# A change to a kernel

A Trainium2 kernel in Tile for eight cores. Each change is traced through the code before it is run; then its result is given, and at the end why.

## The inputs

From the reference program:

~~~python
kernel_name = 'mk_adj_preln_d2_adj_r2_7979e3'
~~~

The reference program's inputs, by name, type and shape, before any split over the cores:

~~~text
x: bfloat16 [16, 512, 384]
adj: bfloat16 [16, 512, 512]
L0_gnn_W_left: bfloat16 [2, 384, 384]
L0_gnn_W_right: bfloat16 [2, 384, 384]
L0_gnn_W_lin: bfloat16 [2, 384, 384]
L0_gnn_b_lin: bfloat16 [2, 384]
L0_gnn_ln_a: bfloat16 [2, 384]
L0_gnn_ln_b: bfloat16 [2, 384]
L1_gnn_W_left: bfloat16 [384, 384]
L1_gnn_b_left: bfloat16 [384]
L1_gnn_W_self: bfloat16 [384, 384]
L1_gnn_b_self: bfloat16 [384]
L1_gnn_W_right: bfloat16 [384, 384]
L1_gnn_b_right: bfloat16 [384]
L1_gnn_gamma: bfloat16 [384]
L1_gnn_beta: bfloat16 [384]
~~~

## The kernel

This version passes the check below.

~~~python
import contextlib
import concourse.bass as bass
import concourse.tile as tile
from concourse import mybir
from concourse.libnrt import PhysicalAddress, get_dma_mask_from_physical, logical_to_physical_core_id
F32 = mybir.dt.float32
BF16 = mybir.dt.bfloat16
U16 = mybir.dt.uint16
U32 = mybir.dt.uint32
ALU = mybir.AluOpType
ACT = mybir.ActivationFunctionType
AX = mybir.AxisListType
ET = mybir.EngineType
P = 128
S = 512
H = 384
NB = 2
IB = S // P
WARM = 13
START = ([[0], [1], [2], [3]], [[0, 1], [2, 3]])
HB = H // P
SCALE = 1.0 / float(H) ** 0.5
CORES = ("core_a", "core_b", "hbm")
def input_shard_spec():
    return {"x": (CORES, None, None), "adj": (CORES, None, None)}
ENGINES = ("pe", "act", "dve", "pool", "link", "store")
LAT_FROM = {"pe": 200, "act": 160, "dve": 150, "pool": 110, "link": 0, "store": 0, "dma": 0, None: 0}
class V:
    def __init__(self, pool, shape, dt, name, tag=None, bufs=None):
        self.args = (pool, shape, dt, name, tag, bufs)
        self.tag = tag
        self.t = None
        self.left = 0
        self.live = False
    def __call__(self):
        if self.t is None:
            pool, shape, dt, name, tag, bufs = self.args
            kw = {} if tag is None else {"tag": tag}
            if bufs is not None:
                kw["bufs"] = bufs
            self.t = pool.tile(shape, dt, name=name, **kw)
        return self.t
    def __getitem__(self, idx):
        return self()[idx]
class Op:
    __slots__ = ("seq", "alts", "deps", "users", "bonus", "vs", "eng", "start", "end", "rank", "nleft", "skip", "fn", "name", "grp")
class Sched:
    def __init__(self, caps):
        self.ops = []
        self.writer = {}
        self.readers = {}
        self.caps = caps
        self.bonus = 0
        self.grp = None
    def add(self, name, alts, r=(), w=(), at=None, skip=None):
        op = Op()
        op.seq, op.alts, op.name, op.skip = len(self.ops), alts, name, skip
        op.bonus, op.eng, op.start, op.grp = self.bonus, None, None, self.grp
        op.end = at
        deps, vs = {}, {}
        for k in r:
            if k in self.writer:
                deps[self.writer[k].seq] = self.writer[k]
        for k in w:
            if k in self.writer:
                deps[self.writer[k].seq] = self.writer[k]
            for q in self.readers.get(k, ()):
                deps[q.seq] = q
        for k in r:
            self.readers.setdefault(k, []).append(op)
        for k in w:
            self.writer[k] = op
            self.readers[k] = []
        for k in list(r) + list(w):
            v = k[0] if isinstance(k, tuple) else k
            if isinstance(v, V) and v.tag is not None:
                vs[id(v)] = v
        op.deps = [d for q, d in deps.items() if q != op.seq]
        op.vs = list(vs.values())
        op.users = []
        for d in op.deps:
            d.users.append(op)
        self.ops.append(op)
        return op
    def run(self, noise=lambda op: 0.0):
        ops = self.ops
        for op in ops:
            if op.alts:
                op.eng = op.start = op.end = None
            for v in op.vs:
                v.left, v.live = 0, False
        for op in ops:
            for v in op.vs:
                v.left += 1
        for op in reversed(ops):
            dur = op.alts[0][1] if op.alts else 0
            lat = LAT_FROM[op.alts[0][0]] if op.alts else 0
            op.rank = dur + max((u.rank - u.bonus + lat for u in op.users), default=0) + op.bonus
            op.nleft = len(op.deps)
        for op in ops:
            op.rank += noise(op)
        free = {e: 0.0 for e in ENGINES}
        live = {}
        frees = []
        pool = []
        order = []
        done = 0
        def ready_at(op, eng):
            t = 0.0
            for d in op.deps:
                lat = LAT_FROM[d.eng]
                if d.eng == eng:
                    lat = {"pe": 0, "act": 90, "dve": 125, "pool": 60}.get(eng, 0)
                t = max(t, d.end + lat)
            return t
        def finish(op):
            nonlocal done
            stack = [op]
            while stack:
                o = stack.pop()
                done += 1
                for v in o.vs:
                    v.left -= 1
                    if v.left == 0 and v.live:
                        frees.append((o.end, v.tag))
                for u in o.users:
                    u.nleft -= 1
                    if u.nleft == 0:
                        if u.skip is not None and u.skip():
                            u.end = max(d.end for d in u.deps)
                            u.eng = u.deps[0].eng
                            stack.append(u)
                        else:
                            pool.append((u, {a[0]: ready_at(u, a[0]) for a in u.alts}))
        for op in ops:
            if not op.alts:
                op.eng = "dma"
        for op in ops:
            if not op.alts:
                finish(op)
            elif not op.deps:
                pool.append((op, {a[0]: 0.0 for a in op.alts}))
        running = []
        t = 0.0
        total = len(ops)
        while done < total:
            for op in [o for o in running if o.end <= t]:
                running.remove(op)
                finish(op)
            for f in [f for f in frees if f[0] <= t]:
                frees.remove(f)
                live[f[1]] -= 1
            progress = True
            while progress:
                progress = False
                for e in ENGINES:
                    if free[e] > t:
                        continue
                    best = None
                    for op, ra in pool:
                        if e not in ra or ra[e] > t or (best is not None and op.rank <= best.rank):
                            continue
                        need = {}
                        for v in op.vs:
                            if not v.live:
                                need[v.tag] = need.get(v.tag, 0) + 1
                        if any(live.get(g, 0) + n > self.caps[g] for g, n in need.items()):
                            continue
                        if len(op.alts) > 1:
                            mine = t + next(a[1] for a in op.alts if a[0] == e)
                            worse = False
                            for a in op.alts:
                                if a[0] != e:
                                    back = sum(min(x[1] for x in o.alts if x[0] == a[0]) for o, rb in pool
                                               if a[0] in rb and rb[a[0]] <= t and o.rank > op.rank)
                                    if max(free[a[0]], t, ra[a[0]]) + back + a[1] < mine:
                                        worse = True
                            if worse:
                                continue
                        best = op
                    if best is None:
                        continue
                    alt = next(a for a in best.alts if a[0] == e)
                    dur = alt[1]
                    if e == "pe":
                        dur *= 0.82 if t < 10000 else 1.0
                    best.eng, best.start, best.end, best.fn = e, t, t + dur, alt[2]
                    free[e] = best.end
                    for v in best.vs:
                        if not v.live:
                            v.live = True
                            live[v.tag] = live.get(v.tag, 0) + 1
                    pool[:] = [x for x in pool if x[0] is not best]
                    running.append(best)
                    order.append(best)
                    progress = True
            nxt = [o.end for o in running] + [f[0] for f in frees] + [x for _, ra in pool for x in ra.values()] + list(free.values())
            nxt = [x for x in nxt if x > t]
            if not nxt:
                if done >= total:
                    break
                raise RuntimeError("schedule stuck at " + ", ".join(o.name for o, _ in pool))
            t = min(nxt)
        order.sort(key=lambda o: (o.start, o.seq))
        return order
KIND = {'T': -4502, 'bna': 49, 'd': 320, 'dT': 4518, 'hrelu': 3186, 'load': 2549, 'max': 1984, 'pmc': -6366, 'pp': 1143, 'rc': -1840, 'sel': 291, 'sq': 4135, 'u': -633, 'udev': 1664, 've': -9797, 'xadd': -2724, 'z': 2141, 'zs': 1578}
STAGE = {(0, 1): 12470, (1, 1): 2629, (2, 0): -10149, (2, 1): -6441}
def pe_ns(*cols):
    return sum(c / 1.95 + 2.0 for c in cols)
def kernel(tc, ins, outs):
    nc = tc.nc
    out = outs[0]
    with contextlib.ExitStack() as st:
        cst = st.enter_context(tc.tile_pool(name="cst", bufs=1))
        wk = st.enter_context(tc.tile_pool(name="wk", bufs=2))
        sm = st.enter_context(tc.tile_pool(name="sm", bufs=8))
        ps = st.enter_context(tc.tile_pool(name="ps", bufs=8, space=bass.MemoryType.PSUM))
        NP = NB * IB
        land = [cst.tile([P, 7, H], BF16, name=f"land{k}") for k in range(NP)]
        cc = st.enter_context(tc.collective(replica_groups=[list(range(8))], shared_outs=[t[:] for t in land], sems=NP + 1))
        caps = {"bank": 8, "hT": 4, "hv0": 2, "hv1": 2, "hv2": 2, "ud": 2, "t": 4, "e": 4, "a": 8, "z": 6, "t1": 3, "t2": 3,
                "T3": 8, "hb": 3, "junk": 2}
        sch = Sched(caps)
        add = sch.add
        def W(shape, name, tag, dt=BF16):
            return V(wk, shape, dt, name, tag, caps[tag])
        def bank(shape, dt, name):
            return V(ps, shape, dt, name, "bank")
        def small(n, name):
            return V(sm, [P, n], F32, name, None, 12)
        ones = cst.tile([P, P], BF16, name="ones")
        nc.vector.memset(ones[:], 1.0)
        mhalf = cst.tile([P, 2], F32, name="mhalf")
        nc.vector.memset(mhalf[:], -0.5)
        half = cst.tile([P, 1], F32, name="half")
        nc.vector.memset(half[:], 0.5)
        one1 = cst.tile([P, 1], BF16, name="one1")
        nc.vector.memset(one1[:], 1.0)
        ab = cst.tile([P, P], BF16, name="ab")
        nc.gpsimd.memset(ab[:], 0.0)
        warm = cst.tile([P, S], BF16, name="warm")
        nc.vector.memset(warm[:], 0.0)
        wps = ps.tile([P, S], F32, name="wps", tag="bank")
        for _ in range(WARM):
            nc.tensor.matmul(wps[:], lhsT=warm[:, 0:P], rhs=warm[:], start=True, stop=True)
        clock = [1.3]
        def arrive(key, nbytes):
            clock[0] += nbytes / 330e3
            add("load", [], w=[key], at=(clock[0] + 0.95) * 1e3)
        def load(t, src, key, nbytes):
            nc.sync.dma_start(out=t, in_=src)
            arrive(key, nbytes)
        def load_x(b):
            t = cst.tile([P, IB, H], BF16, name=f"x{b}")
            for hf in range(2):
                load(t[:, 2 * hf:2 * hf + 2, :], ins["x"][b, 2 * hf * P:(2 * hf + 2) * P].rearrange("(i p) h -> p i h", p=P), ("x", b, hf), 196608)
            return t
        def load_adj(b):
            t = cst.tile([P, IB, S], BF16, name=f"adj{b}")
            load(t[:], ins["adj"][b].rearrange("(i p) j -> p i j", p=P), ("adj", b), 524288)
            return t
        def load_w(ap, name):
            t = cst.tile([P, HB, H], BF16, name=name)
            load(t[:], ap.rearrange("(o p) h -> p o h", p=P), name, 294912)
            return t
        def load_row(ap, name):
            t = cst.tile([P, H], BF16, name=name)
            load(t[:], ap.unsqueeze(0).broadcast_to([P, H]), name, 98304)
            return t
        xs = [None] * NB
        adj = [None] * NB
        Wl, Wr, Wn = [None] * 2, [None] * 2, [None] * 2
        blin = [None] * 2
        xs[0] = load_x(0)
        adj[0] = load_adj(0)
        Wr[0] = load_w(ins["L0_gnn_W_right"][0], "wr0")
        Wl[0] = load_w(ins["L0_gnn_W_left"][0], "wl0")
        xs[1] = load_x(1)
        Wn[0] = load_w(ins["L0_gnn_W_lin"][0], "wn0")
        blin[0] = load_row(ins["L0_gnn_b_lin"][0], "blin0")
        nc.sync.dma_start(out=ab[0:HB, :], in_=ins["L0_gnn_ln_a"][0].rearrange("(k p) -> k p", p=P))
        nc.sync.dma_start(out=ab[HB:2 * HB, :], in_=ins["L0_gnn_ln_b"][0].rearrange("(k p) -> k p", p=P))
        arrive("ab", 16384)
        adj[1] = load_adj(1)
        Wr[1] = load_w(ins["L0_gnn_W_right"][1], "wr1")
        Wl[1] = load_w(ins["L0_gnn_W_left"][1], "wl1")
        Wn[1] = load_w(ins["L0_gnn_W_lin"][1], "wn1")
        blin[1] = load_row(ins["L0_gnn_b_lin"][1], "blin1")
        b1 = load_row(ins["L0_gnn_ln_b"][1], "b1")
        a1 = load_row(ins["L0_gnn_ln_a"][1], "a1")
        Wv = [load_w(ins[f"L1_gnn_W_{n}"], f"wv{q}") for q, n in enumerate(("left", "self", "right"))]
        bv = [load_row(ins[f"L1_gnn_b_{n}"][:], f"bv{q}") for q, n in enumerate(("left", "self", "right"))]
        gam = load_row(ins["L1_gnn_gamma"][:], "gam")
        bet = load_row(ins["L1_gnn_beta"][:], "bet")
        m3 = cst.tile([P, 3, P], BF16, name="m3")
        nc.gpsimd.affine_select(out=m3[:, 1, :], in_=ones[:], pattern=[[-1, P]], compare_op=ALU.is_equal, fill=0.0, base=0, channel_multiplier=1)
        nc.gpsimd.affine_select(out=m3[:, 2, :], in_=ones[:], pattern=[[1, P]], compare_op=ALU.is_gt, fill=0.0, base=0, channel_multiplier=-1)
        nc.gpsimd.affine_select(out=m3[:, 0, :], in_=ones[:], pattern=[[-1, P]], compare_op=ALU.is_gt, fill=0.0, base=0, channel_multiplier=1)
        ident = m3[:, 1, :]
        mlt = m3[:, 2, :]
        mlt32 = cst.tile([P, P], U32, name="mlt32")
        nc.vector.tensor_copy(out=mlt32[:], in_=mlt)
        xb = [cst.tile([P, IB, H], BF16, name=f"xb{b}") for b in range(NB)]
        x1b = [cst.tile([P, IB, H], BF16, name=f"x1b{b}") for b in range(NB)]
        adjT = [cst.tile([P, IB, S], BF16, name=f"adjT{b}") for b in range(NB)]
        Pm = [cst.tile([P, IB, S], BF16, name=f"pm{b}") for b in range(NB)]
        WnT = [cst.tile([P, HB, H], BF16, name=f"wnT{l}") for l in range(2)]
        WvT = [cst.tile([P, HB, H], BF16, name=f"wvT{n}") for n in range(3)]
        lnc = cst.tile([P, 2 * HB], F32, name="lnc")
        nb1 = cst.tile([P, H], BF16, name="nb1")
        nbet = cst.tile([P, H], BF16, name="nbet")
        def pe(name, cols, fn, r, w):
            add(name, [("pe", pe_ns(*cols), fn)], r, w)
        def tt(name, o, a, b, op, r, w, n=H, pool=True):
            def f(eng):
                return lambda: eng.tensor_tensor(out=o(), in0=a(), in1=b(), op=op)
            alts = [("dve", 67 + n / 1.92, f(nc.vector))]
            if pool:
                alts.append(("pool", 100 + 2 * n, f(nc.gpsimd)))
            add(name, alts, r, w)
        def copy_evac(name, o, a, n, r, w, dve2x=False):
            add(name, [("act", 53 + n / 1.2, lambda: nc.scalar.copy(out=o(), in_=a())),
                       ("dve", 68 + n / (1.92 if dve2x else 0.96), lambda: nc.vector.tensor_copy(out=o(), in_=a()))], r, w)
        def ln_block_stats(src, key, i, mv, q):
            s6 = small(6, "s6")
            add("bn", [("dve", 470, lambda: nc.vector.bn_stats(out=s6[:], in_=src[:, i, :]))], [key], [s6])
            add("bna", [("dve", 76, lambda: nc.vector.bn_aggr(out=mv()[:, 2 * q:2 * q + 2], in_=s6[:]))], [s6], [(mv, q)])
        def ln_norm(src, keys, idx):
            n = len(idx)
            mv = small(2 * n, "mv")
            for q, i in enumerate(idx):
                ln_block_stats(src, keys[q], i, mv, q)
            ve, r = small(n, "ve"), small(n, "r")
            add("ve", [("dve", 70, lambda: nc.vector.tensor_scalar(out=ve[:], in0=mv()[:].rearrange("p (q t) -> p q t", t=2)[:, :, 1], scalar1=1e-5, scalar2=None, op0=ALU.add))],
                [(mv, q) for q in range(n)], [ve])
            add("pow", [("pool", 350 + 157 * n, lambda: nc.gpsimd.tensor_tensor(out=r[:], in0=ve[:], in1=mhalf[:, 0:n], op=ALU.pow))], [ve], [r])
            zz = []
            for q, i in enumerate(idx):
                z = W([P, H], "z", "z")
                add("z", [("dve", 290, lambda z=z, q=q, i=i: nc.vector.tensor_scalar(out=z[:], in0=src[:, i, :], scalar1=mv()[:, 2 * q:2 * q + 1], scalar2=r[:, q:q + 1], op0=ALU.subtract, op1=ALU.mult))],
                    [keys[q], (mv, q), r], [z])
                zz.append(z)
            return zz
        def flip(zz, hT, idx, affine):
            n = len(idx)
            tr = bank([P, HB, n * P], BF16, "tr")
            def f():
                for q in range(n):
                    for k in range(HB):
                        nc.tensor.transpose(out=tr[:, k, q * P:(q + 1) * P], in_=zz[q][:, k * P:(k + 1) * P], identity=ident)
            pe("flip", [P] * (HB * n), f, zz, [tr])
            cs = slice(idx[0] * P, (idx[-1] + 1) * P)
            if affine:
                for k in range(HB):
                    add("hrelu", [("act", 55 + 186 + n * P / 1.2, lambda k=k: nc.scalar.activation(out=hT[:, k, cs], in_=tr[:, k, :], func=ACT.Relu, scale=lnc[:, k:k + 1], bias=lnc[:, HB + k:HB + k + 1]))],
                        [tr, "lnc"], [(hT, k, i) for i in idx])
            else:
                add("hrelu", [("dve", 68 + n * H / 1.92, lambda: nc.vector.tensor_scalar(out=hT[:, :, cs], in0=tr[:], scalar1=0.0, scalar2=None, op0=ALU.max)),
                              ("act", 53 + n * H / 1.2, lambda: nc.scalar.activation(out=hT[:, :, cs], in_=tr[:], func=ACT.Relu))],
                    [tr], [(hT, k, i) for i in idx for k in range(HB)])
        def hkeys(hT, idx=range(IB)):
            return [(hT, k, i) for i in idx for k in range(HB)]
        def centred_wT(w, wkey, t, tkey):
            mp = bank([P, HB], F32, "mp")
            def f():
                for k in range(HB):
                    for o in range(HB):
                        nc.tensor.matmul(mp[:, k:k + 1], lhsT=w[:, o, k * P:(k + 1) * P], rhs=one1[:], start=(o == 0), stop=(o == HB - 1))
            pe("mp", [30] * 9, f, [wkey], [mp])
            mn = small(HB, "mn")
            add("mn", [("dve", 68, lambda: nc.vector.tensor_scalar(out=mn[:], in0=mp[:], scalar1=-1.0 / H, scalar2=None, op0=ALU.mult))], [mp], [mn])
            for k in range(HB):
                p = bank([P, H], BF16, "wtr")
                def f2(k=k, p=p):
                    for o in range(HB):
                        nc.tensor.transpose(out=p[:, o * P:(o + 1) * P], in_=w[:, o, k * P:(k + 1) * P], identity=ident)
                pe("wtr", [P] * HB, f2, [wkey], [p])
                add("wev", [("dve", 325, lambda k=k, p=p: nc.vector.tensor_scalar(out=t[:, k, :], in0=p[:], scalar1=mn[:, k:k + 1], scalar2=None, op0=ALU.add)),
                            ("act", 464, lambda k=k, p=p: nc.scalar.activation(out=t[:, k, :], in_=p[:], func=ACT.Identity, bias=mn[:, k:k + 1]))],
                    [p, mn], [(tkey, k)])
        def centred_row(row, key, name):
            t = row
            junk = W([P, H], "junk", "junk")
            sb = small(1, "sb")
            add("rsum", [("act", 510, lambda: nc.scalar.activation(out=junk[:], in_=row[:], func=ACT.Identity, scale=-1.0 / H, accum_out=sb[:]))], [key], [junk, sb])
            add("rcen", [("dve", 229, lambda: nc.vector.tensor_scalar(out=t[:], in0=row[:], scalar1=sb[:], scalar2=None, op0=ALU.add))], [sb], [key, name])
            return t
        def negated(row, key, t, name):
            add("neg", [("pool", 1132, lambda: nc.gpsimd.tensor_scalar(out=t[:], in0=row[:], scalar1=-1.0, scalar2=None, op0=ALU.mult))], [key], [name])
        def prep_adj(b):
            aT, pm = adjT[b], Pm[b]
            for j in range(IB):
                p = bank([P, S], BF16, "atr")
                def f(j=j, p=p):
                    for i in range(IB):
                        nc.tensor.transpose(out=p[:, i * P:(i + 1) * P], in_=adj[b][:, i, j * P:(j + 1) * P], identity=ident)
                pe("atr", [P] * IB, f, [("adj", b)], [p])
                copy_evac("aTev", lambda j=j: aT[:, j, :], lambda p=p: p[:], S, [p], [("adjT", b, j)], dve2x=True)
                def cp(o, a, n, r, w):
                    add("pmc", [("pool", 90 + n / 1.4, lambda: nc.gpsimd.tensor_copy(out=o(), in_=a())),
                                ("dve", 65 + n / 3.84, lambda: nc.vector.tensor_copy(out=o(), in_=a())),
                                ("act", 93 + n / 1.2, lambda: nc.scalar.copy(out=o(), in_=a()))], r, w)
                cp(lambda j=j: pm[:, j, 0:(j + 1) * P], lambda j=j: aT[:, j, 0:(j + 1) * P], (j + 1) * P, [("adjT", b, j)], [("pm", b, j, 0)])
                if j < IB - 1:
                    cp(lambda j=j: pm[:, j, (j + 1) * P:], lambda j=j: adj[b][:, j, (j + 1) * P:], (IB - 1 - j) * P, [("adj", b)], [("pm", b, j, 1)])
                add("pmd", [("dve", 202, lambda j=j: nc.vector.copy_predicated(out=pm[:, j, j * P:(j + 1) * P], mask=mlt.bitcast(U16), data=adj[b][:, j, j * P:(j + 1) * P]))],
                    [("adj", b)], [("pm", b, j, 0)])
        def sumsq(c):
            junk = W([P, H], "junk", "junk")
            ss = small(1, "ss")
            add("sq", [("act", 464, lambda: nc.scalar.activation(out=junk[:], in_=c[:, 0:H], func=ACT.Square, accum_out=ss[:]))], [c], [junk, ss])
            return ss
        def scaled(c, r):
            z = W([P, H], "z", "z")
            add("zs", [("act", 464, lambda: nc.scalar.activation(out=z[:], in_=c[:, 0:H], func=ACT.Identity, scale=r[:])),
                       ("dve", 525, lambda: nc.vector.tensor_scalar(out=z[:], in0=c[:, 0:H], scalar1=r[:], scalar2=None, op0=ALU.mult))], [c, r], [z])
            return z
        def affine_relu_add(z, a, akey, nb, nbkey, xpb, xkey):
            t1, t2 = W([P, H], "t1", "t1"), W([P, H], "t2", "t2")
            tt("t1", lambda: t1[:], lambda: z[:], lambda: a[:], ALU.mult, [z, akey], [t1])
            tt("t2", lambda: t2[:], lambda: t1[:], lambda: nb[:], ALU.max, [t1, nbkey], [t2], pool=False)
            tt("xadd", lambda: xpb, lambda: t2[:], lambda: xpb, ALU.add, [t2, xkey], [xkey])
        def proj_row(h, wT, wkey, brow, bkey, t, j):
            p = bank([P, H], F32, "hvp")
            def f():
                for k in range(HB):
                    nc.tensor.matmul(p[:], lhsT=h[:, k, j * P:(j + 1) * P], rhs=wT[:, k, :], start=(k == 0), stop=(k == HB - 1))
            pe("hvp", [H] * HB, f, hkeys(h, [j]) + [(wkey, k) for k in range(HB)] + [(t, "one")], [p])
            hb = W([P, H], "hb", "hb")
            o1 = add("hvev", [("dve", 470, lambda: nc.vector.tensor_tensor(out=t[:, j, 0:H], in0=p[:], in1=brow[:], op=ALU.add)),
                              ("act", 372, lambda: nc.scalar.copy(out=hb[:], in_=p[:]))], [p, bkey], [hb, (t, j)])
            add("hvadd", [("pool", 865, lambda: nc.gpsimd.tensor_tensor(out=t[:, j, 0:H], in0=hb[:], in1=brow[:], op=ALU.add))], [hb, bkey], [(t, j)],
                skip=lambda: o1.eng == "dve")
        def ones_col(t, h):
            add("one", [("pool", 40, lambda: nc.gpsimd.memset(t[:, :, H:H + 1], 1.0))], hkeys(h), [(t, "one")])
        def l0_layer(l, b, h):
            hl = W([P, IB, H + 1], "hl", "hv0")
            ones_col(hl, h)
            pj = []
            for w, wkey, nm in ((Wr[l], f"wr{l}", "hv2"), (Wl[l], f"wl{l}", "hv1")):
                t = W([P, HB, S], nm, nm)
                for k in range(HB):
                    p = bank([P, S], F32, "pp")
                    def f(w=w, k=k, p=p):
                        for o in range(HB):
                            nc.tensor.matmul(p[:], lhsT=w[:, o, k * P:(k + 1) * P], rhs=h[:, o, :], start=(o == 0), stop=(o == HB - 1))
                    pe("pp", [S] * HB, f, hkeys(h) + [wkey, (t, "slot")], [p])
                    copy_evac("ppev", lambda t=t, k=k: t[:, k, :], lambda p=p: p[:], S, [p], [(t, k)])
                pj.append(t)
            pR, pL = pj
            udp = bank([P, IB, P], F32, "udp")
            def fd():
                for j in range(IB):
                    js = slice(j * P, (j + 1) * P)
                    for k in range(HB):
                        nc.tensor.matmul(udp[:, j, :], lhsT=h[:, k, js], rhs=pR[:, k, js], start=(k == 0), stop=(k == HB - 1))
            pe("udp", [P] * (IB * HB), fd, hkeys(h) + [(pR, k) for k in range(HB)], [udp])
            ud = W([P, IB, P], "ud", "ud", F32)
            copy_evac("udev", lambda: ud[:], lambda: udp[:], S, [udp], [ud])
            at = []
            for j in range(IB):
                js = slice(j * P, (j + 1) * P)
                u = bank([P, S], F32, "u")
                def f(j=j, js=js, u=u):
                    for k in range(HB):
                        nc.tensor.matmul(u[:, 0:(j + 1) * P], lhsT=h[:, k, js], rhs=pL[:, k, 0:(j + 1) * P], start=(k == 0), stop=(k == HB - 1))
                    if j < IB - 1:
                        for k in range(HB):
                            nc.tensor.matmul(u[:, (j + 1) * P:], lhsT=h[:, k, js], rhs=pR[:, k, (j + 1) * P:], start=(k == 0), stop=(k == HB - 1))
                pe("u", [S] * HB, f, hkeys(h) + [(q, k) for k in range(HB) for q in (pL, pR)], [u])
                add("sel", [("dve", 202, lambda u=u, js=js, j=j: nc.vector.copy_predicated(out=u[:, js], mask=mlt32[:], data=ud[:, j, :]))], [ud], [u])
                t = W([P, S], "t", "t", F32)
                add("t", [("dve", 602, lambda t=t, u=u, j=j: nc.vector.tensor_tensor(out=t[:], in0=u[:], in1=Pm[b][:, j, :], op=ALU.mult))],
                    [u, ("pm", b, j, 0), ("pm", b, j, 1)], [t])
                e = W([P, S], "e", "e")
                add("exp", [("act", 520, lambda t=t, e=e: nc.scalar.activation(out=e[:], in_=t[:], func=ACT.Exp, scale=SCALE))], [t], [e])
                a = W([P, S], "a", "a")
                tt("a", lambda a=a: a[:], lambda e=e: e[:], lambda j=j: adjT[b][:, j, :], ALU.mult, [e, ("adjT", b, j)], [a], n=S)
                at.append(a)
            for j in range(IB):
                proj_row(h, WnT[l], ("wnT", l), blinc[l], f"blinc{l}", hl, j)
            hn = W([P, HB, S], "hn", "hT")
            zz = []
            for i in range(IB):
                c = bank([P, H + 1], F32, "c")
                def f(i=i, c=c):
                    for j in range(IB):
                        nc.tensor.matmul(c[:], lhsT=at[j][:, i * P:(i + 1) * P], rhs=hl[:, j, :], start=(j == 0), stop=(j == IB - 1))
                pe("c", [H + 1] * IB, f, at + [(hl, j) for j in range(IB)] + [(hl, "one")], [c])
                ss = sumsq(c)
                es, sd, dn, r = small(1, "es"), small(1, "sd"), small(1, "dn"), small(1, "r")
                add("es", [("dve", 66, lambda c=c, es=es: nc.vector.tensor_scalar(out=es[:], in0=c[:, H:H + 1], scalar1=1e-10, scalar2=1e-3, op0=ALU.add, op1=ALU.mult))], [c], [es])
                add("pow", [("pool", 505, lambda ss=ss, sd=sd: nc.gpsimd.tensor_tensor(out=sd[:], in0=ss[:], in1=half[:], op=ALU.pow))], [ss], [sd])
                add("dn", [("dve", 70, lambda dn=dn, sd=sd, es=es: nc.vector.scalar_tensor_tensor(out=dn[:], in0=sd[:], scalar=(H - 1.0) ** -0.5, in1=es[:], op0=ALU.mult, op1=ALU.add))], [sd, es], [dn])
                add("rc", [("dve", 75, lambda r=r, dn=dn: nc.vector.reciprocal(out=r[:], in_=dn[:]))], [dn], [r])
                z = scaled(c, r)
                if l == 0:
                    zz.append(z)
                else:
                    affine_relu_add(z, a1, "a1", nb1, "nb1", xb[b][:, i, :], ("xb", b, i))
                if i % 2 == 1:
                    idx = [i - 1, i]
                    if l == 1:
                        zz = ln_norm(xb[b], [("xb", b, q) for q in idx], idx)
                    flip(zz, hn, idx, l == 0)
                    zz = []
            if l == 1:
                for i in range(IB):
                    tt("x1b", lambda i=i: x1b[b][:, i, :], lambda i=i: xb[b][:, i, :], lambda: bet[:], ALU.add, [("xb", b, i), "bet"], [("x1b", b, i)])
            return hn
        def l1_layer(b, h):
            Ts, T3s, Zs = [], [], []
            for i in range(IB):
                isl = slice(i * P, (i + 1) * P)
                u = bank([P, S], F32, "u")
                def f(u=u, isl=isl):
                    for k in range(HB):
                        nc.tensor.matmul(u[:], lhsT=h[:, k, isl], rhs=h[:, k, :], start=(k == 0), stop=(k == HB - 1))
                pe("u1", [S] * HB, f, hkeys(h), [u])
                m, nm, Z = small(1, "m"), small(1, "nm"), small(1, "Z")
                add("max", [("dve", 600, lambda u=u, m=m: nc.vector.reduce_max(out=m[:], in_=u[:], axis=AX.X))], [u], [m])
                add("nm", [("dve", 70, lambda m=m, nm=nm: nc.vector.tensor_scalar(out=nm[:], in0=m[:], scalar1=-SCALE, scalar2=None, op0=ALU.mult))], [m], [nm])
                e = W([P, S], "e", "e")
                add("exp1", [("act", 664, lambda u=u, nm=nm, e=e, Z=Z: nc.scalar.activation(out=e[:], in_=u[:], func=ACT.Exp, scale=SCALE, bias=nm[:], accum_out=Z[:]))], [u, nm], [e, Z])
                d = W([P, S], "d", "t")
                tt("d", lambda d=d: d[:], lambda e=e: e[:], lambda i=i: adj[b][:, i, :], ALU.mult, [e], [d], n=S)
                dT = bank([P, S], BF16, "dT")
                def f2(d=d, dT=dT):
                    for j in range(IB):
                        nc.tensor.transpose(out=dT[:, j * P:(j + 1) * P], in_=d[:, j * P:(j + 1) * P], identity=ident)
                pe("dT", [P] * IB, f2, [d], [dT])
                T, T3 = W([P, S], "T", "a"), W([P, 3, P], "T3", "T3")
                copy_evac("T", lambda T=T: T[:], lambda dT=dT: dT[:], S, [dT], [T], dve2x=True)
                tt("T3", lambda T3=T3: T3[:], lambda T=T, isl=isl: T[:, isl].unsqueeze(1).broadcast_to([P, 3, P]), lambda: m3[:], ALU.mult, [T], [T3])
                Ts.append(T)
                T3s.append(T3)
                Zs.append(Z)
            hv = []
            for n in range(3):
                t = W([P, IB, H + 1], f"hv{n}", f"hv{n}")
                ones_col(t, h)
                for j in range(IB):
                    proj_row(h, WvT[n], ("wvT", n), bvc[n], f"bvc{n}", t, j)
                hv.append(t)
            for i in range(IB):
                T, T3, Z = Ts[i], T3s[i], Zs[i]
                c = bank([P, H + 1], F32, "c")
                def f(i=i, T=T, T3=T3, c=c):
                    mm = [(T[:, j * P:(j + 1) * P], hv[0 if j > i else 2][:, j, :]) for j in range(IB) if j != i]
                    mm += [(T3[:, n, :], hv[n][:, i, :]) for n in range(3)]
                    for q, (lt, rh) in enumerate(mm):
                        nc.tensor.matmul(c[:], lhsT=lt, rhs=rh, start=(q == 0), stop=(q == len(mm) - 1))
                pe("c1", [H + 1] * 6, f, [T, T3] + [(hv[0 if j > i else 2], j) for j in range(IB) if j != i] + [(hv[n], i) for n in range(3)] + [(hv[n], "one") for n in range(3)], [c])
                ss = sumsq(c)
                sp, q2, ve, r = small(1, "sp"), small(1, "q2"), small(1, "ve"), small(1, "r")
                add("sp", [("dve", 70, lambda sp=sp, Z=Z, c=c: nc.vector.scalar_tensor_tensor(out=sp[:], in0=Z[:], scalar=1e-10, in1=c[:, H:H + 1], op0=ALU.mult, op1=ALU.add))], [Z, c], [sp])
                add("q2", [("dve", 70, lambda sp=sp, q2=q2: nc.vector.scalar_tensor_tensor(out=q2[:], in0=sp[:], scalar=1e-12, in1=sp[:], op0=ALU.mult, op1=ALU.mult))], [sp], [q2])
                add("ve", [("dve", 70, lambda ve=ve, ss=ss, q2=q2: nc.vector.scalar_tensor_tensor(out=ve[:], in0=ss[:], scalar=1.0 / H, in1=q2[:], op0=ALU.mult, op1=ALU.add))], [ss, q2], [ve])
                add("pow", [("pool", 505, lambda r=r, ve=ve: nc.gpsimd.tensor_tensor(out=r[:], in0=ve[:], in1=mhalf[:, 0:1], op=ALU.pow))], [ve], [r])
                z = scaled(c, r)
                affine_relu_add(z, gam, "gam", nbet, "nbet", x1b[b][:, i, :], ("x1b", b, i))
                o = add("send", [("pool", 700, lambda k=b * IB + i: send(k))], [("x1b", b, i)], [("sent", b, i)])
                o.name = ("send", b * IB + i)
                k = b * IB + i
                add("link", [("link", 1900, None)], [("sent", b, i)], [("landed", k)])
                add("fly", [("store", 2300, None)], [("landed", k), ("stored", k - 1)], [("stored", k)])
        first, last = [True], [None]
        def send(k):
            src = x1b[k // IB][:, k % IB, :]
            for arm in tc.SwitchCoreId([ET.Pool, ET.SP], n=256):
                me = arm.logical % 8
                base = arm.logical - me
                ph0 = logical_to_physical_core_id(base, arm.node_id_4)
                pa0 = PhysicalAddress.from_phys(ph0, node_id=arm.node_id_4)
                if me != 0:
                    mask = get_dma_mask_from_physical(int(arm) % 128, ph0)
                    cc.remote_dma(land[k][:, me - 1, :], src, remote_sem=cc.sems[k], local_sem=cc.sems[NP], pid=pa0.pnc, routing_id=pa0.rid, dma_engine_mask=mask)
                    if k == last[0]:
                        cc.wait_inc(cc.sems[NP], bin(mask).count("1") * NP, acquire_for_writing=[t[:] for t in x1b], block_collective=True)
                else:
                    if first[0]:
                        cc.wait_entry_barrier(synchronizes=[])
                    b, i = divmod(k, IB)
                    nc.sync.dma_start(out=out[b, i * P:(i + 1) * P, :], in_=src)
                    arrivals = sum(bin(get_dma_mask_from_physical(logical_to_physical_core_id(base + q, arm.node_id_4), ph0)).count("1") for q in range(1, 8))
                    cc.wait_inc(cc.sems[k], arrivals, acquire=[land[k][:]])
                    nc.sync.dma_start(
                        out=out.rearrange("(r b) (i p) h -> b i p r h", b=NB, p=P)[b, i, :, 1:, :],
                        in_=land[k][:])
            first[0] = False
        BONUS = 8000
        hT = [W([P, HB, S], f"h0{b}", "hT") for b in range(NB)]
        blinc, bvc = [None] * 2, [None] * 3
        for b in range(NB):
            sch.bonus = BONUS * (1 - b)
            for idx in START[b]:
                flip(ln_norm(xs[b], [("x", b, i // 2) for i in idx], idx), hT[b], idx, False)
            prep_adj(b)
        sch.bonus = 0
        centred_wT(Wn[0], "wn0", WnT[0], ("wnT", 0))
        blinc[0] = centred_row(blin[0], "blin0", "blinc0")
        lnp = bank([P, P], BF16, "lnp")
        pe("lnp", [P], lambda: nc.tensor.transpose(out=lnp[:], in_=ab[:], identity=ident), ["ab"], [lnp])
        add("lnc", [("dve", 70, lambda: nc.vector.tensor_copy(out=lnc[:], in_=lnp[:, 0:2 * HB]))], [lnp], ["lnc"])
        centred_wT(Wn[1], "wn1", WnT[1], ("wnT", 1))
        blinc[1] = centred_row(blin[1], "blin1", "blinc1")
        negated(b1, "b1", nb1, "nb1")
        negated(bet, "bet", nbet, "nbet")
        for b in range(NB):
            for i in range(IB):
                tt("xb", lambda b=b, i=i: xb[b][:, i, :], lambda b=b, i=i: xs[b][:, i, :], lambda: b1[:], ALU.add, [("x", b, i // 2), "b1"], [("xb", b, i)])
        for n in range(3):
            centred_wT(Wv[n], f"wv{n}", WvT[n], ("wvT", n))
            bvc[n] = centred_row(bv[n], f"bv{n}", f"bvc{n}")
        for l in range(2):
            for b in range(NB):
                sch.bonus = BONUS * (1 - b)
                sch.grp = (l, b)
                hT[b] = l0_layer(l, b, hT[b])
        for b in range(NB):
            sch.bonus = BONUS * (1 - b)
            sch.grp = (2, b)
            l1_layer(b, hT[b])
        order = sch.run(lambda op: KIND.get(op.name if isinstance(op.name, str) else op.name[0], 0) + STAGE.get(op.grp, 0))
        last[0] = [o.name[1] for o in order if o.name[0] == "send"][-1]
        busy = {e: sum(o.end - o.start for o in order if o.eng == e) for e in ENGINES}
        print("planned", max(o.end for o in order), {e: round(v) for e, v in busy.items()})
        with tc.manual_schedule(engines={ET.PE, ET.Activation, ET.DVE, ET.Pool}):
            for o in order:
                if o.fn is not None:
                    o.fn()
~~~

## The check

Each version is built for the chip and then run in the instruction-level simulator with its race detector on. The run must end, and the outputs must be finite and agree with the reference within bounds. A version can fail by a data race, a semaphore race, a deadlock, NaN or inf, wrong values, a read of memory that it has not written, or a refusal by the build. The simulator fills memory that was never written with NaN and refuses most reads of bytes that still belong to an earlier tile. Tile gives a tile its slot at its first write; tiles of one tag take their slots in the order in which the code first writes them, while other ready work may be reordered; a deadlock over slots is found when the kernel is built.

## Change 1, to the kernel above

~~~diff
--- before.py
+++ after.py
@@ -19,10 +19,19 @@
 WARM = 13
 START = ([[0], [1], [2], [3]], [[0, 1], [2, 3]])
 HB = H // P
+NW = 5
+SH = H // 8
 SCALE = 1.0 / float(H) ** 0.5
 CORES = ("core_a", "core_b", "hbm")
 def input_shard_spec():
-    return {"x": (CORES, None, None), "adj": (CORES, None, None)}
+    return {
+        "x": (CORES, None, None),
+        "adj": (CORES, None, None),
+        "L0_gnn_W_lin": (None, CORES, None),
+        "L1_gnn_W_left": (CORES, None),
+        "L1_gnn_W_self": (CORES, None),
+        "L1_gnn_W_right": (CORES, None),
+    }
 ENGINES = ("pe", "act", "dve", "pool", "link", "store")
 LAT_FROM = {"pe": 200, "act": 160, "dve": 150, "pool": 110, "link": 0, "store": 0, "dma": 0, None: 0}
 class V:
@@ -203,8 +212,8 @@
             t = min(nxt)
         order.sort(key=lambda o: (o.start, o.seq))
         return order
-KIND = {'T': -4502, 'bna': 49, 'd': 320, 'dT': 4518, 'hrelu': 3186, 'load': 2549, 'max': 1984, 'pmc': -6366, 'pp': 1143, 'rc': -1840, 'sel': 291, 'sq': 4135, 'u': -633, 'udev': 1664, 've': -9797, 'xadd': -2724, 'z': 2141, 'zs': 1578}
-STAGE = {(0, 1): 12470, (1, 1): 2629, (2, 0): -10149, (2, 1): -6441}
+KIND = {'max': 4243, 'lnc': 6102, 'z': 471, 'rc': -1653, 'fly': -1170, 'link': -7139, 'rcen': 839, 'arrive': 3225, 'rsum': -2527, 'zs': 1914, 'pmc': 424, 'xadd': -1002, 'sp': 3, 'udev': 1787, 'x1b': 7047, 'exp': -3591, 'dT': -208, 'atr': -1379, 'hvp': -1115, 't1': 3299, 'sq': -3292, 'c1': -740, 'lnp': 624, 'q2': 463, 'T': 153, 'pow': 1696, 'exp1': -219, 'one': -1680, 'bna': 1545, 'dn': -1239, 'hrelu': -878, 'flip': 928, 'mn': -2123, 'tot': 4263, 'aTev': 553}
+STAGE = {(0, 0): 19930, (1, 1): 771, (2, 0): -10976, (0, 1): 9653, (2, 1): -24989}
 def pe_ns(*cols):
     return sum(c / 1.95 + 2.0 for c in cols)
 def kernel(tc, ins, outs):
@@ -217,7 +226,10 @@
         ps = st.enter_context(tc.tile_pool(name="ps", bufs=8, space=bass.MemoryType.PSUM))
         NP = NB * IB
         land = [cst.tile([P, 7, H], BF16, name=f"land{k}") for k in range(NP)]
-        cc = st.enter_context(tc.collective(replica_groups=[list(range(8))], shared_outs=[t[:] for t in land], sems=NP + 1))
+        NS = NW * HB
+        share = cst.tile([P, NS * SH + 2 * NS], BF16, name="share")
+        shares = cst.tile([P, 8, NS * SH + 2 * NS], BF16, name="shares")
+        cc = st.enter_context(tc.collective(replica_groups=[list(range(8))], shared_outs=[t[:] for t in land] + [shares[:]], sems=NP + 2))
         caps = {"bank": 8, "hT": 4, "hv0": 2, "hv1": 2, "hv2": 2, "ud": 2, "t": 4, "e": 4, "a": 8, "z": 6, "t1": 3, "t2": 3,
                 "T3": 8, "hb": 3, "junk": 2}
         sch = Sched(caps)
@@ -234,8 +246,8 @@
         nc.vector.memset(mhalf[:], -0.5)
         half = cst.tile([P, 1], F32, name="half")
         nc.vector.memset(half[:], 0.5)
-        one1 = cst.tile([P, 1], BF16, name="one1")
-        nc.vector.memset(one1[:], 1.0)
+        wsh = cst.tile([P, NW, H], BF16, name="wsh")
+        nc.gpsimd.memset(wsh[:], 0.0)
         ab = cst.tile([P, P], BF16, name="ab")
         nc.gpsimd.memset(ab[:], 0.0)
         warm = cst.tile([P, S], BF16, name="warm")
@@ -269,14 +281,16 @@
             return t
         xs = [None] * NB
         adj = [None] * NB
-        Wl, Wr, Wn = [None] * 2, [None] * 2, [None] * 2
+        Wl, Wr = [None] * 2, [None] * 2
         blin = [None] * 2
         xs[0] = load_x(0)
+        load(wsh[0:SH, 0:2, :], ins["L0_gnn_W_lin"].rearrange("l p h -> p l h"), ("wsh", 0), 73728)
+        for q, n in enumerate(("left", "self", "right")):
+            load(wsh[0:SH, 2 + q, :], ins[f"L1_gnn_W_{n}"][:, :], ("wsh", 1 + q), 36864)
         adj[0] = load_adj(0)
         Wr[0] = load_w(ins["L0_gnn_W_right"][0], "wr0")
         Wl[0] = load_w(ins["L0_gnn_W_left"][0], "wl0")
         xs[1] = load_x(1)
-        Wn[0] = load_w(ins["L0_gnn_W_lin"][0], "wn0")
         blin[0] = load_row(ins["L0_gnn_b_lin"][0], "blin0")
         nc.sync.dma_start(out=ab[0:HB, :], in_=ins["L0_gnn_ln_a"][0].rearrange("(k p) -> k p", p=P))
         nc.sync.dma_start(out=ab[HB:2 * HB, :], in_=ins["L0_gnn_ln_b"][0].rearrange("(k p) -> k p", p=P))
@@ -284,11 +298,9 @@
         adj[1] = load_adj(1)
         Wr[1] = load_w(ins["L0_gnn_W_right"][1], "wr1")
         Wl[1] = load_w(ins["L0_gnn_W_left"][1], "wl1")
-        Wn[1] = load_w(ins["L0_gnn_W_lin"][1], "wn1")
         blin[1] = load_row(ins["L0_gnn_b_lin"][1], "blin1")
         b1 = load_row(ins["L0_gnn_ln_b"][1], "b1")
         a1 = load_row(ins["L0_gnn_ln_a"][1], "a1")
-        Wv = [load_w(ins[f"L1_gnn_W_{n}"], f"wv{q}") for q, n in enumerate(("left", "self", "right"))]
         bv = [load_row(ins[f"L1_gnn_b_{n}"][:], f"bv{q}") for q, n in enumerate(("left", "self", "right"))]
         gam = load_row(ins["L1_gnn_gamma"][:], "gam")
         bet = load_row(ins["L1_gnn_beta"][:], "bet")
@@ -298,9 +310,12 @@
         nc.gpsimd.affine_select(out=m3[:, 0, :], in_=ones[:], pattern=[[-1, P]], compare_op=ALU.is_gt, fill=0.0, base=0, channel_multiplier=1)
         ident = m3[:, 1, :]
         mlt = m3[:, 2, :]
+        idsum = cst.tile([P, SH + 1], BF16, name="idsum")
+        nc.vector.tensor_copy(out=idsum[:, 0:SH], in_=m3[:, 1, 0:SH])
+        nc.vector.memset(idsum[:, SH:SH + 1], 1.0)
         mlt32 = cst.tile([P, P], U32, name="mlt32")
         nc.vector.tensor_copy(out=mlt32[:], in_=mlt)
-        xb = [cst.tile([P, IB, H], BF16, name=f"xb{b}") for b in range(NB)]
+        xb = xs
         x1b = [cst.tile([P, IB, H], BF16, name=f"x1b{b}") for b in range(NB)]
         adjT = [cst.tile([P, IB, S], BF16, name=f"adjT{b}") for b in range(NB)]
         Pm = [cst.tile([P, IB, S], BF16, name=f"pm{b}") for b in range(NB)]
@@ -360,24 +375,37 @@
                     [tr], [(hT, k, i) for i in idx for k in range(HB)])
         def hkeys(hT, idx=range(IB)):
             return [(hT, k, i) for i in idx for k in range(HB)]
-        def centred_wT(w, wkey, t, tkey):
-            mp = bank([P, HB], F32, "mp")
-            def f():
-                for k in range(HB):
-                    for o in range(HB):
-                        nc.tensor.matmul(mp[:, k:k + 1], lhsT=w[:, o, k * P:(k + 1) * P], rhs=one1[:], start=(o == 0), stop=(o == HB - 1))
-            pe("mp", [30] * 9, f, [wkey], [mp])
-            mn = small(HB, "mn")
-            add("mn", [("dve", 68, lambda: nc.vector.tensor_scalar(out=mn[:], in0=mp[:], scalar1=-1.0 / H, scalar2=None, op0=ALU.mult))], [mp], [mn])
+        def turn_shares():
+            sums = share[:, NS * SH:].bitcast(F32)
+            for q0, q1 in ((0, 8), (8, NS)):
+                p = bank([P, q1 - q0, SH + 1], F32, "shp")
+                def f(q0=q0, q1=q1, p=p):
+                    for q in range(q0, q1):
+                        n, k = divmod(q, HB)
+                        nc.tensor.matmul(p[:, q - q0, :], lhsT=wsh[:, n, k * P:(k + 1) * P], rhs=idsum[:], start=True, stop=True)
+                pe("shp", [64] * (q1 - q0), f, [("wsh", q) for q in range(4)], [p])
+                copy_evac("shev", lambda q0=q0, q1=q1: share[:, q0 * SH:q1 * SH].rearrange("p (q e) -> p q e", e=SH), lambda p=p: p[:, :, 0:SH], (q1 - q0) * SH, [p], [("share", q0)])
+                add("shs", [("dve", 75, lambda q0=q0, q1=q1, p=p: nc.vector.tensor_copy(out=sums[:, q0:q1], in_=p[:, :, SH]))], [p], [("share", q0, 1)])
+            def send_round():
+                inc = cc.remote_dma_broadcast_einops(shares[:], share[:], remote_sem=cc.sems[NP + 1], repeat="R p f -> S p R f")
+                cc.wait_inc(cc.sems[NP + 1], inc, acquire=[shares[:]])
+            add("round", [("pool", 150, send_round)], [("share", 0), ("share", 8), ("share", 0, 1), ("share", 8, 1)], ["sharing"])
+            add("arrive", [("link", 9000, None)], ["sharing"], ["shares"])
+            tot, mn = small(NS, "tot"), small(NS, "mn")
+            add("tot", [("dve", 200, lambda: nc.vector.reduce_sum(out=tot[:], in_=shares[:, :, NS * SH:].bitcast(F32).rearrange("p r q -> p q r"), axis=AX.X))], ["shares"], [tot])
+            add("mn", [("dve", 68, lambda: nc.vector.tensor_scalar(out=mn[:], in0=tot[:], scalar1=-1.0 / H, scalar2=None, op0=ALU.mult))], [tot], [mn])
+            return mn
+        def centred_wT(n, mn, t, tkey):
             for k in range(HB):
-                p = bank([P, H], BF16, "wtr")
-                def f2(k=k, p=p):
-                    for o in range(HB):
-                        nc.tensor.transpose(out=p[:, o * P:(o + 1) * P], in_=w[:, o, k * P:(k + 1) * P], identity=ident)
-                pe("wtr", [P] * HB, f2, [wkey], [p])
-                add("wev", [("dve", 325, lambda k=k, p=p: nc.vector.tensor_scalar(out=t[:, k, :], in0=p[:], scalar1=mn[:, k:k + 1], scalar2=None, op0=ALU.add)),
-                            ("act", 464, lambda k=k, p=p: nc.scalar.activation(out=t[:, k, :], in_=p[:], func=ACT.Identity, bias=mn[:, k:k + 1]))],
-                    [p, mn], [(tkey, k)])
+                q = n * HB + k
+                def o(k=k):
+                    return t[:, k, :].rearrange("p (r e) -> p r e", e=SH)
+                def i(q=q):
+                    return shares[:, :, q * SH:(q + 1) * SH]
+                add("wev", [("dve", 235, lambda o=o, i=i, q=q: nc.vector.tensor_scalar(out=o(), in0=i(), scalar1=mn[:, q:q + 1], scalar2=None, op0=ALU.add)),
+                            ("act", 510, lambda o=o, i=i, q=q: nc.scalar.activation(out=o(), in_=i(), func=ACT.Identity, bias=mn[:, q:q + 1])),
+                            ("pool", 1140, lambda o=o, i=i, q=q: nc.gpsimd.tensor_scalar(out=o(), in0=i(), scalar1=mn[:, q:q + 1], scalar2=None, op0=ALU.add))],
+                    ["shares", mn], [(tkey, k)])
         def centred_row(row, key, name):
             t = row
             junk = W([P, H], "junk", "junk")
@@ -564,7 +592,7 @@
                 k = b * IB + i
                 add("link", [("link", 1900, None)], [("sent", b, i)], [("landed", k)])
                 add("fly", [("store", 2300, None)], [("landed", k), ("stored", k - 1)], [("stored", k)])
-        first, last = [True], [None]
+        last = [None]
         def send(k):
             src = x1b[k // IB][:, k % IB, :]
             for arm in tc.SwitchCoreId([ET.Pool, ET.SP], n=256):
@@ -578,8 +606,6 @@
                     if k == last[0]:
                         cc.wait_inc(cc.sems[NP], bin(mask).count("1") * NP, acquire_for_writing=[t[:] for t in x1b], block_collective=True)
                 else:
-                    if first[0]:
-                        cc.wait_entry_barrier(synchronizes=[])
                     b, i = divmod(k, IB)
                     nc.sync.dma_start(out=out[b, i * P:(i + 1) * P, :], in_=src)
                     arrivals = sum(bin(get_dma_mask_from_physical(logical_to_physical_core_id(base + q, arm.node_id_4), ph0)).count("1") for q in range(1, 8))
@@ -587,7 +613,6 @@
                     nc.sync.dma_start(
                         out=out.rearrange("(r b) (i p) h -> b i p r h", b=NB, p=P)[b, i, :, 1:, :],
                         in_=land[k][:])
-            first[0] = False
         BONUS = 8000
         hT = [W([P, HB, S], f"h0{b}", "hT") for b in range(NB)]
         blinc, bvc = [None] * 2, [None] * 3
@@ -597,20 +622,21 @@
                 flip(ln_norm(xs[b], [("x", b, i // 2) for i in idx], idx), hT[b], idx, False)
             prep_adj(b)
         sch.bonus = 0
-        centred_wT(Wn[0], "wn0", WnT[0], ("wnT", 0))
+        wmean = turn_shares()
+        centred_wT(0, wmean, WnT[0], ("wnT", 0))
         blinc[0] = centred_row(blin[0], "blin0", "blinc0")
         lnp = bank([P, P], BF16, "lnp")
         pe("lnp", [P], lambda: nc.tensor.transpose(out=lnp[:], in_=ab[:], identity=ident), ["ab"], [lnp])
         add("lnc", [("dve", 70, lambda: nc.vector.tensor_copy(out=lnc[:], in_=lnp[:, 0:2 * HB]))], [lnp], ["lnc"])
-        centred_wT(Wn[1], "wn1", WnT[1], ("wnT", 1))
+        centred_wT(1, wmean, WnT[1], ("wnT", 1))
         blinc[1] = centred_row(blin[1], "blin1", "blinc1")
         negated(b1, "b1", nb1, "nb1")
         negated(bet, "bet", nbet, "nbet")
         for b in range(NB):
             for i in range(IB):
-                tt("xb", lambda b=b, i=i: xb[b][:, i, :], lambda b=b, i=i: xs[b][:, i, :], lambda: b1[:], ALU.add, [("x", b, i // 2), "b1"], [("xb", b, i)])
+                tt("xb", lambda b=b, i=i: xb[b][:, i, :], lambda b=b, i=i: xs[b][:, i, :], lambda: b1[:], ALU.add, ["b1"], [("xb", b, i), ("x", b, i // 2)])
         for n in range(3):
-            centred_wT(Wv[n], f"wv{n}", WvT[n], ("wvT", n))
+            centred_wT(2 + n, wmean, WvT[n], ("wvT", n))
             bvc[n] = centred_row(bv[n], f"bv{n}", f"bvc{n}")
         for l in range(2):
             for b in range(NB):
~~~

### Trace

1. Hunks in order.
 - Constants: `NW = 5`, `SH = 48`; five weights become row shards per core.
 - `KIND`/`STAGE`: new planning ranks.
 - Collective: tiles `share` [128, 750] and `shares` [128, 8, 750] bf16, `shares` joins `shared_outs`, `sems` goes from 9 to 10.
 - Constants in SBUF: `one1` goes; `wsh` [128, 5, 384] and `idsum` [128, 49] come.
 - Loads: `wn*` and `wv*` go; four loads into `wsh[0:48]` come.
 - `xb = xs`: the residual sum is made in place.
 - `turn_shares`: two PSUM tiles of tag `bank`, a broadcast on `cc.sems[9]`, then `tot` and `mn`; `centred_wT` reads `shares`.
 - `send`: rank 0 loses `cc.wait_entry_barrier`.
 - Call sites: new arguments; the `xb` op also writes `("x", b, i // 2)`.

2. Shapes of the loads. `L0_gnn_W_lin` with `(None, CORES, None)` is [2, 48, 384] per core, and `"l p h -> p l h"` gives [48, 2, 384], matching `wsh[0:SH, 0:2, :]`. Each L1 weight is [48, 384], going to slots 2, 3 and 4. Rows 48 to 127 come from `nc.gpsimd.memset(wsh[:], 0.0)`, traced before the loads, so Tile orders the overlapping writes. Every row that the matmul contracts over is written.

3. The turn, by hand. For q=0, n=0 and k=0: `lhsT=wsh[:, 0, 0:128]`, `rhs=idsum[:]`. Column e<48 of the output is `wsh[e, 0, m]`; column 48 sums all rows, 80 of them zero. q=7 is n=2, k=1; q=14 is n=4, k=2, written at index 6 of the second tile. `idsum` is written in both pieces: columns 0:48 from the identity, column 48 by memset.

4. Does a PSUM tile fit a bank, and can `start=True` eight times in one bank lose data? Sizes are 8·49·4 = 1568 and 7·49·4 = 1372 bytes, below 2048. The Trainium skill's PSUM page says the starting flag clears written-bits over the bank, not data. Each output slice gets exactly one matmul, so no partial sum is lost. Operands are bf16 in SBUF and the output is fp32 in PSUM, which TensorE may write.

5. Evacuation. `share[:, 0:384]` and `share[:, 384:720]` take 8·48 and 7·48 elements from `p[:, :, 0:SH]`. The sums go to `share[:, 720:].bitcast(F32)`: 30 bf16 are 15 fp32 at byte 1440, a multiple of 4. `sums[:, 0:8]` and `sums[:, 8:15]` cover all 15. ACT or DVE reads the bank for `shev`, and DVE reads it for `shs`. Can ACT and DVE collide there? The planner permits overlap, but Tile tracks PSUM by bank and serialises a same-bank pair of two engines. The collision closes.

6. The broadcast reads all 750 elements. `round` lists `("share", 0)`, `("share", 8)`, `("share", 0, 1)` and `("share", 8, 1)`: all four writers precede it in the plan, and Tile sees the real accesses. Nothing writes `share` afterwards, so an outstanding local read has no later writer to race with.

7. Semaphores. `sems=NP + 2` is 10, so index 9 exists. Indices 0..7 count block arrivals and 8 counts local sends, as before; 9 is used once, waited with the count `inc` returned by the call. No other increment can meet that wait in the printed lines. The internals of the helper are not printed.

8. Could removal of the entry barrier leave a remote write unguarded? Previously nonzero ranks issued `cc.remote_dma` without an explicit barrier, and only rank 0, which sends nothing, had the explicit wait. Now every core, rank 0 included, issues `cc.remote_dma_broadcast_einops` before any `send`. A nonzero rank's later `send` follows its own wait for all shares, rank 0's included, so rank 0 has entered by then. For the first broadcast the protection must lie in the library call; that line is left out, and nothing printed contradicts it.

9. Hang on Pool? `send_round` issues its send, then waits. All eight cores trace the same order up to there, since the core switch occurs only in `send`. Each send needs local PE, ACT and DVE work placed earlier in the plan, and that work has no dependence on `shares`. No core waits for `shares` before sending, so no cycle through it appears.

10. Reads of `shares`. `cc.wait_inc(..., acquire=[shares[:]])` ties later readers to the arrival. `tot` reads `shares[:, :, 720:].bitcast(F32)`: row stride 750 bf16 = 375 fp32, offset 360, both whole. Rearranged to p q r and reduced over r it gives [128, 15] fp32. `mn` is its product with -1/384. All eight slots must be filled: `"R p f -> S p R f"` names every sender R for every receiver S, own rank included. All of `share` was written, so no NaN bytes travel.

11. Values. The old `t[p, k, e']` was `w[e', k*128+p]` plus minus the mean over rows. The new one is `shares[p, r, q*48+e]` = shard r's row e, column k*128+p, put at column r*48+e. With shard r belonging to rank r these agree, and `mn[:, q]` is the full 384-row mean. The printed output uses `me` as the r of `(r b)` for x sharded by the same `CORES`, which supports that rank order; the broadcast's own indexing is not printed.

12. Engines for `wev`: DVE, ACT and now Pool, all with SBUF operands [128, 8, 48] and a [128, 1] fp32 scalar. Pool touches no PSUM here, so the placement is legal.

13. In-place residual. `xb = xs`, so the add at i=0 destroys x block 0. Who still needs it? `bn` and `z` of `ln_norm(xs[b], [("x", b, i // 2) ...])`, both added earlier with that key as a read. The add now writes `("x", b, i // 2)`, so it depends on these readers and on the load. Blocks 0 and 1 share key ("x", b, 0): the second add follows the first harmlessly. For i=3 the key is ("x", b, 1), also right. Emission is by start time, so the readers are traced first and Tile keeps the write-after-read. Layer 1 and `x1b` read through `("xb", b, i)`.

14. Plan and slots. `arrive` has `fn` None on `link` and is skipped at emission. A retuned rank may change order, yet the planner starts an op only when dependencies have ended and each tag is below its cap, so emission stays topological and slots are released before reuse. Whether the greedy plan gets stuck under the new ranks cannot be computed by hand. `mn` and `tot` are single tiles of their names, so no slot recycles under `wev`.

15. Space in `cst`: added 1500 + 12000 + 3840 + 98 bytes; removed 5·2304 + 2·3072 = 17664 plus `one1`. Growth is about nil. No printed use of `one1`, `Wn`, `Wv` or `first` remains.

16. Weighing: no fault was found. The riskiest new access is the read of `shares` after remote writes, held by `cc.wait_inc(cc.sems[NP + 1], inc, acquire=[shares[:]])`; the next is the in-place `xb`, held by the added `("x", b, i // 2)` key. Residual doubt lies in the implicit barrier and a stuck plan. The forecast is a pass.

Verdict before the run: it passes the check (chance of passing: 84 in 100).

### Result

The version produced NaN or inf.

~~~text
concourse.bass_interp.WorkerFailure: Worker process crashed during simulation: 3 (exit code 1), 6 (exit code 1), 7 (exit code 1)
Worker 3 raised bass_rust.NonfiniteError: share_114 has 1 nonfinite elements, 0.0010416666666666667%
(The other workers' errors are in this exception's `raised`, and on stderr.)
~~~

## Trying a fix

Worker 3 reports one nonfinite element in `share_114`. The share of 0.0010416666666666667% is 1/96000, and 96000 is 128·750, the whole `share` tile counted in bf16. Workers 6 and 7 also crashed; their errors are not printed. Columns 720 to 749 hold 15 fp32 sums, written through `share[:, NS * SH:].bitcast(F32)`. The broadcast reads `share[:]` as bf16, so the low half of each sum counts as a number. Those 16 mantissa bits are arbitrary, and all ones in the eight exponent positions make a NaN or infinity: about 1 in 256 for random bits, fewer for short sums. The change's packing of fp32 into a bf16 message set this off. A repair must send real bf16 values. Splitting each sum into a rounded value and its remainder keeps width 750, the collective calls and nearly all the precision. The receiving `bitcast(F32)` must go too.

~~~diff
--- before.py
+++ after.py
@@ -377,5 +377,5 @@
             return [(hT, k, i) for i in idx for k in range(HB)]
         def turn_shares():
-            sums = share[:, NS * SH:].bitcast(F32)
+            hi, lo = share[:, NS * SH:NS * SH + NS], share[:, NS * SH + NS:]
             for q0, q1 in ((0, 8), (8, NS)):
                 p = bank([P, q1 - q0, SH + 1], F32, "shp")
@@ -386,5 +386,8 @@
                 pe("shp", [64] * (q1 - q0), f, [("wsh", q) for q in range(4)], [p])
                 copy_evac("shev", lambda q0=q0, q1=q1: share[:, q0 * SH:q1 * SH].rearrange("p (q e) -> p q e", e=SH), lambda p=p: p[:, :, 0:SH], (q1 - q0) * SH, [p], [("share", q0)])
-                add("shs", [("dve", 75, lambda q0=q0, q1=q1, p=p: nc.vector.tensor_copy(out=sums[:, q0:q1], in_=p[:, :, SH]))], [p], [("share", q0, 1)])
+                def split(q0=q0, q1=q1, p=p):
+                    nc.vector.tensor_copy(out=hi[:, q0:q1], in_=p[:, :, SH])
+                    nc.vector.tensor_tensor(out=lo[:, q0:q1], in0=p[:, :, SH], in1=hi[:, q0:q1], op=ALU.subtract)
+                add("shs", [("dve", 150, split)], [p], [("share", q0, 1)])
             def send_round():
                 inc = cc.remote_dma_broadcast_einops(shares[:], share[:], remote_sem=cc.sems[NP + 1], repeat="R p f -> S p R f")
@@ -392,7 +395,10 @@
             add("round", [("pool", 150, send_round)], [("share", 0), ("share", 8), ("share", 0, 1), ("share", 8, 1)], ["sharing"])
             add("arrive", [("link", 9000, None)], ["sharing"], ["shares"])
-            tot, mn = small(NS, "tot"), small(NS, "mn")
-            add("tot", [("dve", 200, lambda: nc.vector.reduce_sum(out=tot[:], in_=shares[:, :, NS * SH:].bitcast(F32).rearrange("p r q -> p q r"), axis=AX.X))], ["shares"], [tot])
-            add("mn", [("dve", 68, lambda: nc.vector.tensor_scalar(out=mn[:], in0=tot[:], scalar1=-1.0 / H, scalar2=None, op0=ALU.mult))], [tot], [mn])
+            tot, mn = V(sm, [P, 2 * NS], F32, "tot", None, 1), small(NS, "mn")
+            def mean():
+                nc.vector.tensor_tensor(out=tot[:, 0:NS], in0=tot[:, 0:NS], in1=tot[:, NS:2 * NS], op=ALU.add)
+                nc.vector.tensor_scalar(out=mn[:], in0=tot[:, 0:NS], scalar1=-1.0 / H, scalar2=None, op0=ALU.mult)
+            add("tot", [("dve", 300, lambda: nc.vector.reduce_sum(out=tot[:], in_=shares[:, :, NS * SH:].rearrange("p r q -> p q r"), axis=AX.X))], ["shares"], [tot])
+            add("mn", [("dve", 140, mean)], [tot], [mn, tot])
             return mn
         def centred_wT(n, mn, t, tkey):
~~~

Columns 720:735 carry rounded sums and 735:750 carry remainders, all finite bf16, so `share` has no stray halves. Each remainder uses one PSUM and one SBUF input. The 30 totals are folded to 15 before the scaling. `tot` grows to 120 bytes but takes one buffer instead of twelve, so space shrinks. New planned durations may shift the order. The main doubt is a second fault that the crash hid, in the broadcast's synchronisation or in values. Chance of passing: 83 in 100.

The patched version passed the check.

The run confirms that 30 finite bf16 columns per core pass; the precision of the split was not measured apart, and the patched version was not run on a chip. The patch removes the elements that read as nonfinite bf16. The received fp32 view would have given correct sums, so the patch quiets the check by another encoding and corrects no wrong value. It gives up the full fp32 sums and adds DVE instructions. "A repair must send real bf16 values" is too narrow: each element has to be finite in the dtype it is sent as. No other printed line sends fp32 as bf16.

## Why change 1 failed

The deciding rule, borne out by the message and the run, is that the finiteness check judges bytes by the dtype they are read under. A correct fp32 sum can therefore be reported when its halves are read as two bf16 numbers. The message does not name the access that raised it; likely it is the broadcast's read of `share[:]`.

Before the change no such bytes existed: each core loaded whole weights, and the column sums stayed in fp32 in `mp`, never inside a bf16 message.

On a chip the failing version's copy would likely carry the same bytes, and `tot` would read correct fp32 sums, so there the check objects to no wrong value. The patched version changes the bytes sent: a rounded sum and its remainder, added again after arrival.

The trace in hindsight. Step 10 went wrong: "All of `share` was written, so no NaN bytes travel." It assumed that NaN could come only from unwritten memory. Step 5 had noted the fp32 sums bitcast into a BF16 tile and checked only byte alignment and coverage; neither step asked what the low half of a sum looks like as bf16. The printed `cst.tile([P, NS * SH + 2 * NS], BF16, name="share")`, beside `share[:, NS * SH:].bitcast(F32)` and the whole-tile read `share[:]`, showed it: 1920 low halves per core.

Step 10 also says that `cc.wait_inc` ties the readers, which holds, as `shares[:]` is in `acquire`. Step 9 treats that wait as holding Pool; by default it executes nothing, so its no-cycle finding stands for a simpler reason. Step 8 credits the wait with holding a nonzero rank's `send`; the readers of `shares` wait, not that `send` itself. The order comes instead through the `x1b` data, which depend on weights read from `shares`. Steps 2 to 4 and 13 hold.

To carry over. When fp32 values are packed by bitcast into a bf16 tile that is then moved whole under its bf16 dtype, check whether the fp32 low halves can read as bf16 inf or NaN; a finite value and fully written bytes do not satisfy a finiteness check made by the dtype of the read.
